# A change to a kernel

A Trainium2 kernel in Tile for eight cores. Each change is traced through the code before it is run; then its result is given, and at the end why.

## The inputs

From the reference program:

~~~python
kernel_name = 'mk_adj_resnorm_d1_adj_r2_177c25'
_drawn_inputs = setup_float32
def setup_float32(seed: int=0):
    np.random.seed(seed)
    _w = jnp.asarray
    def _rec_inputs():
        import jax
        import jax.numpy as jnp
        _gk = jax.random.key(0)
        x = -0.0002928 + 1 * jax.random.normal(jax.random.fold_in(_gk, 1), (4096, 256), jnp.float32)
        _a = jax.random.bernoulli(jax.random.fold_in(_gk, 2), 0.000976562, (4096, 4096))
        _a = jnp.logical_or(_a, jnp.eye(4096, dtype=bool))
        _af = _a.astype(jnp.float32)
        adj = _af
        return (x, adj)
    x, adj = _rec_inputs()
    def _L0_gnn_setup():
        import jax, jax.numpy as jnp
        import numpy as np
        N = 4096
        F_IN = 256
        F_OUT = 256
        DENSITY = 0.01
        key = jax.random.key(0)
        k_x, k_adj, k_w, k_b = jax.random.split(key, 4)
        input_features = jax.random.normal(k_x, (N, F_IN), dtype=jnp.float32)
        adj = (jax.random.uniform(k_adj, (N, N)) < DENSITY).astype(jnp.float32)
        idx = jnp.arange(N)
        adj = adj.at[idx, idx].set(1.0)
        W = jax.random.normal(k_w, (F_IN, F_OUT), dtype=jnp.float32) / np.sqrt(F_IN)
        b = jax.random.normal(k_b, (F_OUT,), dtype=jnp.float32) * 0.01
        return {'input_features': input_features, 'adj': adj, 'W': W, 'b': b}
    _L0_gnn_all = _L0_gnn_setup()
    _L0_gnn_in = {k: v for k, v in _L0_gnn_all.items() if k in ('W', 'b')}
    del _L0_gnn_all
    return {'x': x, 'adj': adj, 'L0_gnn_W': _L0_gnn_in['W'], 'L0_gnn_b': _L0_gnn_in['b']}
def setup_float32(seed=0):
    import zlib
    import numpy as np
    out = dict(_drawn_inputs(seed))
    spreads = {}
    factors = {'L0_gnn_b': 5.607}
    for name, (base, spread) in spreads.items():
        noise = np.random.default_rng([zlib.crc32(name.encode()), seed]).standard_normal(out[name].shape)
        drawn = base * np.exp(spread * noise) if base else spread * noise
        out[name] = jnp.asarray(drawn.astype(out[name].dtype))
    for name, factor in factors.items():
        out[name] = (out[name] * factor).astype(out[name].dtype)
    return out
def setup_inputs():
    return {k: jnp.asarray(v).astype(jnp.bfloat16) for k, v in setup_float32(0).items()}
~~~

## The kernel

This version passes the check below.

~~~python
import contextlib
import numpy as np
import concourse.bass as bass
from concourse import mybir
from concourse.libnrt import (
    PhysicalAddress,
    get_dma_mask_from_physical,
    logical_to_physical_core_id,
)
BF16 = mybir.dt.bfloat16
F32 = mybir.dt.float32
U32 = mybir.dt.uint32
ALU = mybir.AluOpType
ACTF = mybir.ActivationFunctionType
AX = mybir.AxisListType
ENG = mybir.EngineType
N, F = 4096, 256
ROWS = N // 8
XW = 2 * F + 2
YW = F + 2
def input_shard_spec():
    return {"adj": (("hbm", "core_a"), "core_b")}
def _phys(arm, rank):
    return logical_to_physical_core_id(
        arm.logical - arm.logical % 8 + rank, arm.node_id_4, trn_type="TRN2"
    )
def _target(arm, rank):
    phys = _phys(arm, rank)
    pa = PhysicalAddress.from_phys(phys)
    return dict(
        pid=pa.pnc,
        routing_id=pa.rid,
        dma_engine_mask=get_dma_mask_from_physical(arm.pa.phys, phys),
    )
def _incs(arm, rank):
    return bin(get_dma_mask_from_physical(_phys(arm, rank), arm.pa.phys)).count("1")
def _block(rank):
    return 4 * (rank % 2) + 2 * (rank // 4) + (rank // 2) % 2
def kernel(tc, ins, outs):
    nc = tc.nc
    x, adj = ins["x"], ins["adj"]
    W, b = ins["L0_gnn_W"], ins["L0_gnn_b"]
    out = outs[0]
    cst = np.zeros((128, 128 + 2 + 32), np.float32)
    cst[:, :128] = np.eye(128)
    for i in range(128):
        cst[i, 128 + i % 2] = 1.0
        cst[i, 130 + i % 32] = 1.0
    cst_dram = nc.inline_tensor(cst, name="cst_c")
    km_np = np.zeros((2, 128, 2), np.float32)
    km_np[0, :, 0] = 1.0
    km_np[1, :, 1] = 1.0
    km_dram = nc.inline_tensor(km_np, name="km_c")
    with (
        tc.sbuf_pool(name="sb", bufs=1) as sb,
        tc.sbuf_pool(name="jk", bufs=2) as jk,
        tc.psum_pool(name="ps", bufs=1) as psp,
    ):
        pid = nc.partition_id()
        k = (pid // 2) % 2
        is0 = pid == 0
        units = [(wh, r, s) for s in range(2) for r in range(2) for wh in range(2)]
        X, B, AT = {}, {}, {}
        for s in range(2):
            X[s] = sb.tile([128, 4, XW], BF16, name=f"X{s}")
            for r in range(2):
                AT[r, s] = sb.tile([128, 2, 4, 256], U32, name=f"AT{r}{s}")
        for u in units:
            B[u] = sb.tile([128, 8, 256], BF16, name="B%d%d%d" % u)
        def tl(nm, shape, dt=F32):
            return sb.tile(shape, dt, name=nm)
        cs = tl("cs", [128, cst.shape[1]])
        km = tl("km", [128, 2])
        sp = tl("sp", [128, 512])
        idb = tl("idb", [128, 128], BF16)
        qsel = tl("qsel", [128, 4], BF16)
        xres = tl("xres", [128, 4, F], BF16)
        Wt = tl("Wt", [128, 2, F], BF16)
        bb = tl("bb", [128, F], BF16)
        wz = tl("wz", [128, 512], BF16)
        eps = tl("eps", [128, 1])
        warm = tl("warm", [128, 1])
        pd = tl("pd", [128, 2, 8])
        pd2 = tl("pd2", [128, 2, 16])
        pdT = tl("pdT", [128, 32])
        pdr = tl("pdr", [128, 32])
        pdrT = tl("pdrT", [128, 32])
        pds = tl("pds", [128, 8])
        dsb = tl("dsb", [128, 128])
        dTs = tl("dTs", [16, 128])
        drv = tl("drv", [128, 128])
        rdeg = [tl(f"rdeg{r}", [128, 2]) for r in range(2)]
        psend = [tl(f"psend{r}", [128, 2, YW], BF16) for r in range(2)]
        prx = [tl(f"prx{r}", [128, 2, YW], BF16) for r in range(2)]
        gath = [tl(f"gath{m}", [128, 8, F], BF16) for m in range(4)]
        yo = [tl(f"yo{m}", [128, F], BF16) for m in range(4)]
        av = {}
        rows = adj[:, :].rearrange(
            "(v r g a) (q s w) -> v r s q a g w", v=2, r=2, g=8, a=32, q=4, s=2
        )
        for v in range(2):
            av[v, 0] = rows[v][0]
        for wh in range(2):
            off = (1 - k) * ROWS if wh == 0 else k * ROWS
            av[wh, 1] = adj[bass.ds(off + 256, 256), :].rearrange(
                "(g a) (q s w) -> s q a g w", g=8, a=32, q=4, s=2
            )
        xh = x[bass.ds(k * 2048, 2048), :].rearrange(
            "(q s t c e) f -> s q c t (e f)", q=4, s=2, t=4, c=32, e=2
        )
        def load_a(u, g0=0, g1=8, qs=range(4), eng=nc.sync):
            wh, r, s = u
            for q in qs:
                eng.dma_start(
                    out=B[u][32 * q : 32 * q + 32, g0:g1, :], in_=av[wh, r][s][q][:, g0:g1]
                )
        def load_xt(s, t, eng):
            eng.dma_start(out=X[s][:, t, 1 : 2 * F + 1], in_=xh[s][:, :, t, :])
        nc.vector.memset(wz[:], 0.0)
        for s in range(2):
            nc.vector.memset(X[s][:, :, 0 : XW : XW - 1], 1.0)
        nc.vector.memset(eps[:], 1e-5)
        nc.vector.memset(qsel[:], 0.0)
        for q in range(4):
            nc.vector.memset(qsel[32 * q : 32 * q + 32, q : q + 1], 1.0)
        nc.vector.memset(pd2[:], 0.0)
        nc.vector.memset(dsb[:], 0.0)
        nc.vector.memset(drv[:], 0.0)
        nc.vector.memset(sp[:], 0.0)
        ctx = contextlib.ExitStack()
        with ctx:
            ctx.enter_context(
                tc.manual_schedule(
                    engines={ENG.PE, ENG.DVE, ENG.Activation, ENG.Pool, ENG.SP}
                )
            )
            U = units
            load_xt(0, 0, nc.scalar)
            load_xt(0, 1, nc.scalar)
            nc.scalar.activation(warm[:], eps[:], ACTF.Sqrt, bias=eps[:, 0:1])
            load_xt(0, 2, nc.gpsimd)
            load_xt(0, 3, nc.gpsimd)
            nc.gpsimd.dma_start(
                out=km[:], in_=km_dram[bass.ds(k, 1), :, :].rearrange("o p c -> (o p) c")
            )
            load_a(U[0], 0, 4)
            load_a(U[0], 4, 8)
            load_a(U[1])
            load_a(U[2])
            load_a(U[3])
            for q in range(4):
                nc.sync.dma_start(
                    out=X[1][32 * q : 32 * q + 32, :, 1 : 2 * F + 1], in_=xh[1][q]
                )
            for u in U[4:]:
                load_a(u)
            nc.sync.dma_start(out=cs[:], in_=cst_dram[:, :])
            nc.sync.dma_start(out=Wt[:], in_=W[:, :].rearrange("(h p) f -> p h f", p=128))
            nc.sync.dma_start(out=bb[:], in_=b[:].partition_broadcast(128))
            own = (pid % 2) * 2048 + (pid // 4) * 1024 + k * 512
            xr = x[bass.ds(own, ROWS), :]
            nc.sync.dma_start(out=xres[:], in_=xr.rearrange("(m p) f -> p m f", p=128))
            accA = psp.tile([128, 2, 2, 512], F32, name="A")
            accB = [
                [psp.tile([128, 512], F32, name=f"B{wh}{m}") for m in range(2)] for wh in range(2)
            ]
            dps = accB[1][0][:, 272 : 272 + 8].rearrange("p (q k) -> p q k", k=2)
            started = set()
            def acc(u, m):
                return accA[:, u[0], m, :] if u[1] == 0 else accB[u[0]][m][:]
            def compare(u, g0=0, g1=8):
                v = B[u][:, g0:g1, :].rearrange("p g w -> p (g w)")
                nc.vector.tensor_scalar(v, v, 0.0, None, op0=ALU.not_equal)
            def transp(u, t0=0, t1=4, g0=0, g1=8):
                wh, r, s = u
                src = B[u][:].rearrange("p g w -> p (g w)").bitcast(U32)
                src = src.rearrange("p (g t c) -> p t g c", g=8, t=4)[:, t0:t1, g0:g1]
                dst = AT[r, s][:, wh].rearrange("p t (g a) -> p t g a", a=32)[:, t0:t1, g0:g1]
                if t1 - t0 == 1:
                    src, dst = src[:, 0], dst[:, 0]
                nc.vector.transpose(dst, src)
            def degact(r):
                v = AT[r, 0][:].rearrange("p v t i -> p v (t i)").bitcast(BF16)
                v = v.rearrange("p v (t i z) -> p t z v i", t=4, z=2)
                for t in range(4):
                    for z in range(2):
                        junk = jk.tile([128, 2, 256], BF16, name="junk")
                        n = 2 * t + z
                        nc.scalar.activation(
                            junk[:], v[:, t, z], ACTF.Copy, accum_out=pd[:, r, n : n + 1]
                        )
            def degpe(u):
                for kk in range(2):
                    for g in range(8):
                        nc.tensor.matmul(
                            dps[:, :, kk],
                            lhsT=B[u][:, g, 128 * kk : 128 * kk + 128],
                            rhs=qsel[:],
                            start=False,
                            stop=(u == units[7] and kk == 1 and g == 7),
                            skip_group_check=True,
                        )
            def mains(u, ms=(0, 1), ts=range(4)):
                wh, r, s = u
                for t in ts:
                    lv = AT[r, s][:, wh, t, :].bitcast(BF16)
                    lv = lv.rearrange("p (m i z) -> p z m i", m=2, z=2)
                    for z in range(2):
                        for m in ms:
                            st = (wh, r, m) not in started
                            started.add((wh, r, m))
                            nc.tensor.matmul(
                                acc(u, m)[:, z : z + F + 1],
                                lhsT=lv[:, z, m],
                                rhs=X[s][:, t, z * (F + 1) : (z + 1) * (F + 1)],
                                start=st,
                                stop=(s == 1 and t == 3 and z == 1),
                                skip_group_check=True,
                            )
            T = {}
            def tile1(nm, shape, dt=F32):
                T[nm] = sb.tile(shape, dt, name=nm)
                return T[nm]
            cc = ctx.enter_context(
                tc.collective(
                    replica_groups=[list(range(8))],
                    shared_outs=[pdr[:], drv[:], prx[0][:], prx[1][:]] + [t[:] for t in gath],
                    sems=8,
                )
            )
            def p_send(r):
                for arm in tc.SwitchCoreId([ENG.Pool], n=512):
                    sib = arm.logical % 8 ^ 2
                    cc.remote_dma(
                        prx[r][:], psend[r][:], remote_sem=cc.sems[6 + r], **_target(arm, sib)
                    )
                    cc.wait_inc(cc.sems[6 + r], _incs(arm, sib), acquire=[prx[r][:]])
            def own_acc(r):
                return accA[:, bass.ds(k, 1), :, :].rearrange("p o m f -> p (o m) f")
            def deg0_send():
                nc.vector.tensor_tensor(pd[:, 0, :], pd[:, 0, :], pd[:, 1, :], op=ALU.add)
                for v in range(2):
                    nc.vector.tensor_scalar(
                        pd2[:, v, 0:8], pd[:, 0, :], km[:, v : v + 1], None, op0=ALU.mult
                    )
                nc.vector.transpose(pdT[:], pd2[:].rearrange("p v n -> p (v n)"))
                inc = cc.remote_dma_broadcast_einops(
                    pdr[:], pdT[:], remote_sem=cc.sems[0], rearrange="R (S n) c -> S (R n) c"
                )
                cc.wait_inc(cc.sems[0], inc, acquire=[pdr[:]])
            def deg0_fold():
                nc.vector.transpose(pdrT[:], pdr[:])
                nc.vector.tensor_tensor(pds[:], pdrT[:, 0:8], pdrT[:, 16:24], op=ALU.add)
            def deg0_spread(dx):
                for n in range(4):
                    nc.tensor.matmul(
                        dx[:, 0:2],
                        lhsT=sp[:, 128 * n : 128 * n + 128],
                        rhs=pds[:, n:8:4],
                        start=(n == 0),
                        stop=(n == 3),
                        skip_group_check=True,
                    )
                nc.vector.reciprocal(rdeg[0][:], dx[:, 0:2])
            def deg1_pack():
                for v in range(2):
                    nc.scalar.activation(
                        dsb[:, 0:16].rearrange("p (q v k) -> p v q k", q=4, v=2)[:, v],
                        dps,
                        ACTF.Copy,
                        scale=km[:, v : v + 1],
                    )
            def deg1_flip(dx):
                nc.tensor.transpose(dx[:, 128:256], dsb[:], cs[:, 0:128])
                nc.scalar.copy(dTs[:], dx[0:16, 128:256])
                inc = cc.remote_dma_broadcast_einops(
                    drv[0:16, :], dTs[:], remote_sem=cc.sems[1], rearrange="R (S n) c -> S (R n) c"
                )
                cc.wait_inc(cc.sems[1], inc, acquire=[drv[0:16, :]])
            def deg1_recv(dx):
                nc.tensor.matmul(
                    dx[:, 4:6], lhsT=drv[:], rhs=cs[:, 128:130], start=True, stop=True
                )
                nc.vector.reciprocal(rdeg[1][:], dx[:, 4:6])
            def rowsum(r):
                r2 = tile1(f"r2{r}", [128, 2, 2])
                if r == 0:
                    nc.vector.tensor_tensor(
                        r2[:],
                        own_acc(0)[:, :, 0 : F + 2 : F + 1],
                        prx[0][:, :, 0 : F + 2 : F + 1],
                        op=ALU.add,
                    )
                else:
                    for m in range(2):
                        nc.vector.tensor_tensor(
                            r2[:, m],
                            accB[1][m][:, 0 : F + 2 : F + 1],
                            prx[1][:, m, 0 : F + 2 : F + 1],
                            op=ALU.add,
                        )
                nc.vector.reduce_sum(tile1(f"rs{r}", [128, 2])[:], r2[:], axis=AX.X)
            def yadd(m):
                r, mm = divmod(m, 2)
                src = own_acc(0)[:, mm, 1 : F + 1] if r == 0 else accB[1][mm][:, 1 : F + 1]
                nc.vector.tensor_tensor(
                    tile1(f"ybf{m}", [128, F], BF16)[:], src, prx[r][:, mm, 1 : F + 1], op=ALU.add
                )
            def flip(m, bankap):
                tp = bankap[:, 0:128].bitcast(BF16).rearrange("p (h i) -> p h i", h=2)
                for h in range(2):
                    nc.tensor.transpose(
                        tp[:, h, :], T[f"ybf{m}"][:, 128 * h : 128 * h + 128], idb[:]
                    )
                nc.scalar.copy(tile1(f"yT{m}", [128, 2, 128], BF16)[:], tp)
            def wmul(m, z):
                T[f"z{m}"] = z
                for h in range(2):
                    nc.tensor.matmul(
                        z,
                        lhsT=T[f"yT{m}"][:, h, :],
                        rhs=Wt[:, h, :],
                        start=(h == 0),
                        stop=(h == 1),
                        skip_group_check=True,
                    )
            def rd(m):
                return rdeg[m // 2][:, m % 2 : m % 2 + 1]
            def bias(m):
                nc.vector.scalar_tensor_tensor(
                    tile1(f"v{m}", [128, F])[:],
                    bb[:],
                    T[f"rs{m // 2}"][:, m % 2 : m % 2 + 1],
                    T[f"z{m}"],
                    op0=ALU.mult,
                    op1=ALU.add,
                )
            def resid(m):
                nc.vector.scalar_tensor_tensor(
                    tile1(f"u{m}", [128, F])[:],
                    T[f"v{m}"][:],
                    rd(m),
                    xres[:, m, :],
                    op0=ALU.mult,
                    op1=ALU.add,
                )
            def stats(m):
                nc.vector.bn_stats(tile1(f"st{m}", [128, 6])[:], T[f"u{m}"][:])
                nc.vector.bn_aggr(tile1(f"mv{m}", [128, 2])[:], T[f"st{m}"][:])
                nc.scalar.activation(
                    tile1(f"sd{m}", [128, 1])[:], T[f"mv{m}"][:, 1:2], ACTF.Sqrt, bias=eps[:, 0:1]
                )
            def norm(m):
                nc.vector.reciprocal(tile1(f"rstd{m}", [128, 1])[:], T[f"sd{m}"][:])
                nc.vector.tensor_scalar(
                    yo[m][:],
                    T[f"u{m}"][:],
                    T[f"mv{m}"][:, 0:1],
                    T[f"rstd{m}"][:, 0:1],
                    op0=ALU.subtract,
                    op1=ALU.mult,
                )
            def send(m):
                for arm in tc.SwitchCoreId([ENG.Pool], n=512):
                    rank = arm.logical % 8
                    if rank == 0:
                        cc.wait_entry_barrier(synchronizes=[gath[m][:]])
                        tot = sum(_incs(arm, o) for o in range(1, 8))
                        cc.wait_inc(cc.sems[2 + m], tot, acquire=[gath[m][:, 1:8]])
                    else:
                        cc.remote_dma(
                            gath[m][:, _block(rank)],
                            yo[m][:],
                            remote_sem=cc.sems[2 + m],
                            **_target(arm, 0),
                        )
            ov = out[:, :].rearrange("(b m p) f -> m p b f", b=8, m=4)
            for _ in range(8):
                nc.tensor.matmul(
                    accB[1][1][:],
                    lhsT=wz[:, 0:128],
                    rhs=wz[:],
                    start=True,
                    stop=True,
                    skip_group_check=True,
                )
            for g0 in (0, 4):
                compare(U[0], g0, g0 + 4)
                for t in range(4):
                    transp(U[0], t, t + 1, g0, g0 + 4)
                mains(U[0], (g0 // 4,))
            def prep(i):
                compare(U[i])
                transp(U[i], 0, 2)
                transp(U[i], 2, 4)
            for i in range(1, 4):
                prep(i)
                mains(U[i])
                if i % 2 == 1:
                    degact(i // 2)
            prep(4)
            degpe(U[4])
            mains(U[4])
            prep(5)
            degpe(U[5])
            mains(U[5])
            for m in range(2):
                nc.scalar.copy(
                    psend[0][:, m, :],
                    accA[:, bass.ds(1 - k, 1), m, 0:YW].rearrange("p o f -> p (o f)"),
                )
            p_send(0)
            prep(6)
            degpe(U[6])
            mains(U[6])
            deg0_send()
            prep(7)
            degpe(U[7])
            deg1_pack()
            nc.vector.tensor_copy(idb[:], cs[:, 0:128])
            for n in range(4):
                nc.gpsimd.tensor_copy(
                    sp[:, 128 * n + 64 * (n // 2) + n % 2 : 128 * n + 64 * (n // 2) + 64 : 2],
                    cs[:, 130:162],
                )
            deg0_fold()
            rowsum(0)
            yadd(0)
            yadd(1)
            A2 = psp.tile([128, 2, 2, 512], F32, name="A")
            zA, tA, dx, zB = A2[:, 0, 0, :], A2[:, 0, 1, :], A2[:, 1, 0, :], A2[:, 1, 1, :]
            for m in range(2):
                nc.scalar.copy(psend[1][:, m, :], accB[0][m][:, 0:YW])
            p_send(1)
            tB = [psp.tile([128, 512], F32, name=f"B0{m}")[:] for m in range(2)]
            mains(U[7], ts=range(0, 2))
            flip(0, tA)
            flip(1, tA[:, 128:256])
            deg1_flip(dx)
            deg0_spread(dx)
            mains(U[7], (0,), ts=range(2, 4))
            wmul(0, zA[:, 0:F])
            wmul(1, zA[:, F : 2 * F])
            mains(U[7], (1,), ts=range(2, 4))
            bias(0)
            bias(1)
            resid(0)
            resid(1)
            yadd(2)
            flip(2, tB[0])
            stats(0)
            stats(1)
            yadd(3)
            flip(3, tB[1])
            rowsum(1)
            deg1_recv(dx)
            wmul(2, zB[:, 0:F])
            wmul(3, zB[:, F : 2 * F])
            norm(0)
            norm(1)
            send(0)
            send(1)
            bias(2)
            bias(3)
            resid(2)
            resid(3)
            stats(2)
            stats(3)
            norm(2)
            send(2)
            norm(3)
            send(3)
            for m in range(4):
                nc.sync.dma_start(out=ov[m][:, 0], in_=yo[m][:], cond=is0)
                nc.sync.dma_start(out=ov[m][:, 1:8], in_=gath[m][:, 1:8], cond=is0)
~~~

## The check

Each version is built for the chip and then run in the instruction-level simulator with its race detector on. The run must end, and the outputs must be finite and agree with the reference within bounds. A version can fail by a data race, a semaphore race, a deadlock, NaN or inf, wrong values, a read of memory that it has not written, or a refusal by the build. The simulator fills memory that was never written with NaN and refuses most reads of bytes that still belong to an earlier tile. Tile gives a tile its slot at its first write; tiles of one tag take their slots in the order in which the code first writes them, while other ready work may be reordered; a deadlock over slots is found when the kernel is built.

## Change 1, to the kernel above

~~~diff
--- before.py
+++ after.py
@@ -18,6 +18,7 @@
 ROWS = N // 8
 XW = 2 * F + 2
 YW = F + 2
+YP = 384
 def input_shard_spec():
     return {"adj": (("hbm", "core_a"), "core_b")}
 def _phys(arm, rank):
@@ -41,11 +42,13 @@
     x, adj = ins["x"], ins["adj"]
     W, b = ins["L0_gnn_W"], ins["L0_gnn_b"]
     out = outs[0]
-    cst = np.zeros((128, 128 + 2 + 32), np.float32)
+    cst = np.zeros((128, 128 + 128 + 4 + 2), np.float32)
     cst[:, :128] = np.eye(128)
     for i in range(128):
-        cst[i, 128 + i % 2] = 1.0
-        cst[i, 130 + i % 32] = 1.0
+        for j in range(4):
+            cst[32 * j + (i % 64) // 2, 128 + i] = 1.0
+        cst[i, 256 + 2 * (i // 64) + i % 2] = 1.0
+        cst[i, 260 + i % 2] = 1.0
     cst_dram = nc.inline_tensor(cst, name="cst_c")
     km_np = np.zeros((2, 128, 2), np.float32)
     km_np[0, :, 0] = 1.0
@@ -56,66 +59,42 @@
         tc.sbuf_pool(name="jk", bufs=2) as jk,
         tc.psum_pool(name="ps", bufs=1) as psp,
     ):
-        pid = nc.partition_id()
-        k = (pid // 2) % 2
-        is0 = pid == 0
         units = [(wh, r, s) for s in range(2) for r in range(2) for wh in range(2)]
+        U = units
         X, B, AT = {}, {}, {}
         for s in range(2):
             X[s] = sb.tile([128, 4, XW], BF16, name=f"X{s}")
-            for r in range(2):
-                AT[r, s] = sb.tile([128, 2, 4, 256], U32, name=f"AT{r}{s}")
         for u in units:
             B[u] = sb.tile([128, 8, 256], BF16, name="B%d%d%d" % u)
+            AT[u] = sb.tile([128, 4, 256], U32, name="AT%d%d%d" % u)
         def tl(nm, shape, dt=F32):
             return sb.tile(shape, dt, name=nm)
         cs = tl("cs", [128, cst.shape[1]])
+        ident, spread, smask, par = cs[:, 0:128], cs[:, 128:256], cs[:, 256:260], cs[:, 260:262]
         km = tl("km", [128, 2])
-        sp = tl("sp", [128, 512])
         idb = tl("idb", [128, 128], BF16)
         qsel = tl("qsel", [128, 4], BF16)
         xres = tl("xres", [128, 4, F], BF16)
-        Wt = tl("Wt", [128, 2, F], BF16)
-        bb = tl("bb", [128, F], BF16)
+        Wt = tl("Wt", [128, 3, F], BF16)
         wz = tl("wz", [128, 512], BF16)
         eps = tl("eps", [128, 1])
         warm = tl("warm", [128, 1])
-        pd = tl("pd", [128, 2, 8])
-        pd2 = tl("pd2", [128, 2, 16])
+        pd = tl("pd", [128, 4, 8])
+        pd2 = tl("pd2", [128, 2, 2, 8])
         pdT = tl("pdT", [128, 32])
         pdr = tl("pdr", [128, 32])
         pdrT = tl("pdrT", [128, 32])
-        pds = tl("pds", [128, 8])
+        pdm = tl("pdm", [128, 2, 4, 4])
+        dg0 = tl("dg0", [128, 2])
         dsb = tl("dsb", [128, 128])
         dTs = tl("dTs", [16, 128])
         drv = tl("drv", [128, 128])
         rdeg = [tl(f"rdeg{r}", [128, 2]) for r in range(2)]
         psend = [tl(f"psend{r}", [128, 2, YW], BF16) for r in range(2)]
-        prx = [tl(f"prx{r}", [128, 2, YW], BF16) for r in range(2)]
+        prx = [tl(f"prx{r}", [128, 2, YP], BF16) for r in range(2)]
+        ybf = [tl(f"ybf{m}", [128, YP], BF16) for m in range(4)]
         gath = [tl(f"gath{m}", [128, 8, F], BF16) for m in range(4)]
         yo = [tl(f"yo{m}", [128, F], BF16) for m in range(4)]
-        av = {}
-        rows = adj[:, :].rearrange(
-            "(v r g a) (q s w) -> v r s q a g w", v=2, r=2, g=8, a=32, q=4, s=2
-        )
-        for v in range(2):
-            av[v, 0] = rows[v][0]
-        for wh in range(2):
-            off = (1 - k) * ROWS if wh == 0 else k * ROWS
-            av[wh, 1] = adj[bass.ds(off + 256, 256), :].rearrange(
-                "(g a) (q s w) -> s q a g w", g=8, a=32, q=4, s=2
-            )
-        xh = x[bass.ds(k * 2048, 2048), :].rearrange(
-            "(q s t c e) f -> s q c t (e f)", q=4, s=2, t=4, c=32, e=2
-        )
-        def load_a(u, g0=0, g1=8, qs=range(4), eng=nc.sync):
-            wh, r, s = u
-            for q in qs:
-                eng.dma_start(
-                    out=B[u][32 * q : 32 * q + 32, g0:g1, :], in_=av[wh, r][s][q][:, g0:g1]
-                )
-        def load_xt(s, t, eng):
-            eng.dma_start(out=X[s][:, t, 1 : 2 * F + 1], in_=xh[s][:, :, t, :])
         nc.vector.memset(wz[:], 0.0)
         for s in range(2):
             nc.vector.memset(X[s][:, :, 0 : XW : XW - 1], 1.0)
@@ -123,10 +102,13 @@
         nc.vector.memset(qsel[:], 0.0)
         for q in range(4):
             nc.vector.memset(qsel[32 * q : 32 * q + 32, q : q + 1], 1.0)
-        nc.vector.memset(pd2[:], 0.0)
         nc.vector.memset(dsb[:], 0.0)
         nc.vector.memset(drv[:], 0.0)
-        nc.vector.memset(sp[:], 0.0)
+        for r in range(2):
+            nc.vector.memset(prx[r][:, :, YW:YP], 0.0)
+        for m in range(4):
+            nc.vector.memset(ybf[m][:, YW:YP], 0.0)
+        nc.vector.memset(Wt[:, 2, :], 0.0)
         ctx = contextlib.ExitStack()
         with ctx:
             ctx.enter_context(
@@ -134,32 +116,40 @@
                     engines={ENG.PE, ENG.DVE, ENG.Activation, ENG.Pool, ENG.SP}
                 )
             )
-            U = units
-            load_xt(0, 0, nc.scalar)
-            load_xt(0, 1, nc.scalar)
+            rows = adj[:, :].rearrange(
+                "(v r g a) (q s w) -> v r s q a g w", v=2, r=2, g=8, a=32, q=4, s=2
+            )
+            av = {(v, 0): rows[v][0] for v in range(2)}
+            def load_a(u):
+                wh, r, s = u
+                for q in range(4):
+                    nc.sync.dma_start(out=B[u][32 * q : 32 * q + 32], in_=av[wh, r][s][q])
+            def half_x(pid):
+                return x[bass.ds(((pid // 2) % 2) * 2048, 2048), :].rearrange(
+                    "(q s t c e) f -> s q c t (e f)", q=4, s=2, t=4, c=32, e=2
+                )
+            def load_xt(s, t, eng, xh):
+                eng.dma_start(out=X[s][:, t, 1 : 2 * F + 1], in_=xh[s][:, :, t, :])
+            load_a(U[0])
+            pa = nc.scalar.partition_id()
+            ka = (pa // 2) % 2
+            load_xt(0, 0, nc.scalar, half_x(pa))
             nc.scalar.activation(warm[:], eps[:], ACTF.Sqrt, bias=eps[:, 0:1])
-            load_xt(0, 2, nc.gpsimd)
-            load_xt(0, 3, nc.gpsimd)
-            nc.gpsimd.dma_start(
-                out=km[:], in_=km_dram[bass.ds(k, 1), :, :].rearrange("o p c -> (o p) c")
-            )
-            load_a(U[0], 0, 4)
-            load_a(U[0], 4, 8)
+            pg = nc.gpsimd.partition_id()
+            xg = half_x(pg)
+            for t in range(1, 4):
+                load_xt(0, t, nc.gpsimd, xg)
             load_a(U[1])
-            load_a(U[2])
-            load_a(U[3])
-            for q in range(4):
-                nc.sync.dma_start(
-                    out=X[1][32 * q : 32 * q + 32, :, 1 : 2 * F + 1], in_=xh[1][q]
-                )
-            for u in U[4:]:
+            pid = nc.sync.partition_id()
+            k = (pid // 2) % 2
+            is0 = pid == 0
+            for wh in range(2):
+                off = (1 - k) * ROWS if wh == 0 else k * ROWS
+                av[wh, 1] = adj[bass.ds(off + 256, 256), :].rearrange(
+                    "(g a) (q s w) -> s q a g w", g=8, a=32, q=4, s=2
+                )
+            for u in U[2:]:
                 load_a(u)
-            nc.sync.dma_start(out=cs[:], in_=cst_dram[:, :])
-            nc.sync.dma_start(out=Wt[:], in_=W[:, :].rearrange("(h p) f -> p h f", p=128))
-            nc.sync.dma_start(out=bb[:], in_=b[:].partition_broadcast(128))
-            own = (pid % 2) * 2048 + (pid // 4) * 1024 + k * 512
-            xr = x[bass.ds(own, ROWS), :]
-            nc.sync.dma_start(out=xres[:], in_=xr.rearrange("(m p) f -> p m f", p=128))
             accA = psp.tile([128, 2, 2, 512], F32, name="A")
             accB = [
                 [psp.tile([128, 512], F32, name=f"B{wh}{m}") for m in range(2)] for wh in range(2)
@@ -168,26 +158,25 @@
             started = set()
             def acc(u, m):
                 return accA[:, u[0], m, :] if u[1] == 0 else accB[u[0]][m][:]
-            def compare(u, g0=0, g1=8):
-                v = B[u][:, g0:g1, :].rearrange("p g w -> p (g w)")
+            def compare(u):
+                v = B[u][:].rearrange("p g w -> p (g w)")
                 nc.vector.tensor_scalar(v, v, 0.0, None, op0=ALU.not_equal)
             def transp(u, t0=0, t1=4, g0=0, g1=8):
-                wh, r, s = u
                 src = B[u][:].rearrange("p g w -> p (g w)").bitcast(U32)
                 src = src.rearrange("p (g t c) -> p t g c", g=8, t=4)[:, t0:t1, g0:g1]
-                dst = AT[r, s][:, wh].rearrange("p t (g a) -> p t g a", a=32)[:, t0:t1, g0:g1]
+                dst = AT[u][:].rearrange("p t (g a) -> p t g a", a=32)[:, t0:t1, g0:g1]
                 if t1 - t0 == 1:
                     src, dst = src[:, 0], dst[:, 0]
                 nc.vector.transpose(dst, src)
-            def degact(r):
-                v = AT[r, 0][:].rearrange("p v t i -> p v (t i)").bitcast(BF16)
-                v = v.rearrange("p v (t i z) -> p t z v i", t=4, z=2)
+            def degact(u, i):
+                v = AT[u][:].rearrange("p t i -> p (t i)").bitcast(BF16)
+                v = v.rearrange("p (t i z) -> p t z i", t=4, z=2)
                 for t in range(4):
                     for z in range(2):
-                        junk = jk.tile([128, 2, 256], BF16, name="junk")
+                        junk = jk.tile([128, 256], BF16, name="junk")
                         n = 2 * t + z
                         nc.scalar.activation(
-                            junk[:], v[:, t, z], ACTF.Copy, accum_out=pd[:, r, n : n + 1]
+                            junk[:], v[:, t, z], ACTF.Copy, accum_out=pd[:, i, n : n + 1]
                         )
             def degpe(u):
                 for kk in range(2):
@@ -197,13 +186,13 @@
                             lhsT=B[u][:, g, 128 * kk : 128 * kk + 128],
                             rhs=qsel[:],
                             start=False,
-                            stop=(u == units[7] and kk == 1 and g == 7),
+                            stop=(u == U[7] and kk == 1 and g == 7),
                             skip_group_check=True,
                         )
             def mains(u, ms=(0, 1), ts=range(4)):
                 wh, r, s = u
                 for t in ts:
-                    lv = AT[r, s][:, wh, t, :].bitcast(BF16)
+                    lv = AT[u][:, t, :].bitcast(BF16)
                     lv = lv.rearrange("p (m i z) -> p z m i", m=2, z=2)
                     for z in range(2):
                         for m in ms:
@@ -232,46 +221,47 @@
                 for arm in tc.SwitchCoreId([ENG.Pool], n=512):
                     sib = arm.logical % 8 ^ 2
                     cc.remote_dma(
-                        prx[r][:], psend[r][:], remote_sem=cc.sems[6 + r], **_target(arm, sib)
+                        prx[r][:, :, 0:YW], psend[r][:], remote_sem=cc.sems[6 + r],
+                        **_target(arm, sib),
                     )
                     cc.wait_inc(cc.sems[6 + r], _incs(arm, sib), acquire=[prx[r][:]])
-            def own_acc(r):
-                return accA[:, bass.ds(k, 1), :, :].rearrange("p o m f -> p (o m) f")
             def deg0_send():
-                nc.vector.tensor_tensor(pd[:, 0, :], pd[:, 0, :], pd[:, 1, :], op=ALU.add)
-                for v in range(2):
-                    nc.vector.tensor_scalar(
-                        pd2[:, v, 0:8], pd[:, 0, :], km[:, v : v + 1], None, op0=ALU.mult
-                    )
-                nc.vector.transpose(pdT[:], pd2[:].rearrange("p v n -> p (v n)"))
+                nc.vector.tensor_tensor(pd[:, 0:2], pd[:, 0:2], pd[:, 2:4], op=ALU.add)
+                nc.vector.tensor_tensor(
+                    pd2[:].rearrange("p v r n -> p v (r n)"),
+                    pd[:, 0:2, :].rearrange("p r n -> p (r n)")[:, None, :].to_broadcast([128, 2, 16]),
+                    km[:, :, None].to_broadcast([128, 2, 16]),
+                    op=ALU.mult,
+                )
+                nc.vector.transpose(pdT[:], pd2[:].rearrange("p v r n -> p (v r n)"))
                 inc = cc.remote_dma_broadcast_einops(
                     pdr[:], pdT[:], remote_sem=cc.sems[0], rearrange="R (S n) c -> S (R n) c"
                 )
                 cc.wait_inc(cc.sems[0], inc, acquire=[pdr[:]])
             def deg0_fold():
                 nc.vector.transpose(pdrT[:], pdr[:])
-                nc.vector.tensor_tensor(pds[:], pdrT[:, 0:8], pdrT[:, 16:24], op=ALU.add)
             def deg0_spread(dx):
-                for n in range(4):
-                    nc.tensor.matmul(
-                        dx[:, 0:2],
-                        lhsT=sp[:, 128 * n : 128 * n + 128],
-                        rhs=pds[:, n:8:4],
-                        start=(n == 0),
-                        stop=(n == 3),
-                        skip_group_check=True,
-                    )
-                nc.vector.reciprocal(rdeg[0][:], dx[:, 0:2])
+                nc.tensor.matmul(
+                    dx[:, 0:32], lhsT=spread, rhs=pdrT[:], start=True, stop=True,
+                    skip_group_check=True,
+                )
+                nc.vector.tensor_tensor(
+                    pdm[:],
+                    dx[:, 0:32].rearrange("p (a m n) -> p m a n", a=4, m=2),
+                    smask[:, None, None, :].to_broadcast([128, 2, 4, 4]),
+                    op=ALU.mult,
+                )
+                nc.vector.reduce_sum(dg0[:], pdm[:].rearrange("p m a n -> p m (a n)"), axis=AX.X)
+                nc.vector.reciprocal(rdeg[0][:], dg0[:])
             def deg1_pack():
-                for v in range(2):
-                    nc.scalar.activation(
-                        dsb[:, 0:16].rearrange("p (q v k) -> p v q k", q=4, v=2)[:, v],
-                        dps,
-                        ACTF.Copy,
-                        scale=km[:, v : v + 1],
-                    )
+                nc.vector.tensor_tensor(
+                    dsb[:, 0:16].rearrange("p (q v k) -> p q v k", q=4, v=2),
+                    dps[:, :, None, :].to_broadcast([128, 4, 2, 2]),
+                    km[:, None, :, None].to_broadcast([128, 4, 2, 2]),
+                    op=ALU.mult,
+                )
             def deg1_flip(dx):
-                nc.tensor.transpose(dx[:, 128:256], dsb[:], cs[:, 0:128])
+                nc.tensor.transpose(dx[:, 128:256], dsb[:], ident)
                 nc.scalar.copy(dTs[:], dx[0:16, 128:256])
                 inc = cc.remote_dma_broadcast_einops(
                     drv[0:16, :], dTs[:], remote_sem=cc.sems[1], rearrange="R (S n) c -> S (R n) c"
@@ -279,67 +269,49 @@
                 cc.wait_inc(cc.sems[1], inc, acquire=[drv[0:16, :]])
             def deg1_recv(dx):
                 nc.tensor.matmul(
-                    dx[:, 4:6], lhsT=drv[:], rhs=cs[:, 128:130], start=True, stop=True
-                )
-                nc.vector.reciprocal(rdeg[1][:], dx[:, 4:6])
-            def rowsum(r):
-                r2 = tile1(f"r2{r}", [128, 2, 2])
+                    dx[:, 64:66], lhsT=drv[:], rhs=par, start=True, stop=True,
+                    skip_group_check=True,
+                )
+                nc.vector.reciprocal(rdeg[1][:], dx[:, 64:66])
+            def evict(m):
+                r, mm = divmod(m, 2)
                 if r == 0:
-                    nc.vector.tensor_tensor(
-                        r2[:],
-                        own_acc(0)[:, :, 0 : F + 2 : F + 1],
-                        prx[0][:, :, 0 : F + 2 : F + 1],
-                        op=ALU.add,
+                    src = accA[:, bass.ds(ka, 1), mm, 0:YW].rearrange("p o f -> p (o f)")
+                else:
+                    src = accB[1][mm][:, 0:YW]
+                nc.scalar.copy(ybf[m][:, 0:YW], src)
+            def flip_p(m, tp):
+                r, mm = divmod(m, 2)
+                for h in range(3):
+                    nc.tensor.matmul(
+                        tp[:, 128 * h : 128 * h + 128],
+                        lhsT=prx[r][:, mm, 128 * h : 128 * h + 128],
+                        rhs=idb[:], start=(h == 0), stop=False, skip_group_check=True,
                     )
-                else:
-                    for m in range(2):
-                        nc.vector.tensor_tensor(
-                            r2[:, m],
-                            accB[1][m][:, 0 : F + 2 : F + 1],
-                            prx[1][:, m, 0 : F + 2 : F + 1],
-                            op=ALU.add,
-                        )
-                nc.vector.reduce_sum(tile1(f"rs{r}", [128, 2])[:], r2[:], axis=AX.X)
-            def yadd(m):
-                r, mm = divmod(m, 2)
-                src = own_acc(0)[:, mm, 1 : F + 1] if r == 0 else accB[1][mm][:, 1 : F + 1]
-                nc.vector.tensor_tensor(
-                    tile1(f"ybf{m}", [128, F], BF16)[:], src, prx[r][:, mm, 1 : F + 1], op=ALU.add
-                )
-            def flip(m, bankap):
-                tp = bankap[:, 0:128].bitcast(BF16).rearrange("p (h i) -> p h i", h=2)
-                for h in range(2):
-                    nc.tensor.transpose(
-                        tp[:, h, :], T[f"ybf{m}"][:, 128 * h : 128 * h + 128], idb[:]
+            def flip_o(m, tp):
+                for h in range(3):
+                    nc.tensor.matmul(
+                        tp[:, 128 * h : 128 * h + 128],
+                        lhsT=ybf[m][:, 128 * h : 128 * h + 128],
+                        rhs=idb[:], start=False, stop=(h == 2), skip_group_check=True,
                     )
-                nc.scalar.copy(tile1(f"yT{m}", [128, 2, 128], BF16)[:], tp)
+                nc.scalar.copy(tile1(f"yT{m}", [128, YP], BF16)[:], tp[:, 0:YP])
             def wmul(m, z):
                 T[f"z{m}"] = z
-                for h in range(2):
+                for h in range(3):
                     nc.tensor.matmul(
                         z,
-                        lhsT=T[f"yT{m}"][:, h, :],
+                        lhsT=T[f"yT{m}"][:, 128 * h : 128 * h + 128],
                         rhs=Wt[:, h, :],
                         start=(h == 0),
-                        stop=(h == 1),
+                        stop=(h == 2),
                         skip_group_check=True,
                     )
-            def rd(m):
-                return rdeg[m // 2][:, m % 2 : m % 2 + 1]
-            def bias(m):
-                nc.vector.scalar_tensor_tensor(
-                    tile1(f"v{m}", [128, F])[:],
-                    bb[:],
-                    T[f"rs{m // 2}"][:, m % 2 : m % 2 + 1],
-                    T[f"z{m}"],
-                    op0=ALU.mult,
-                    op1=ALU.add,
-                )
             def resid(m):
                 nc.vector.scalar_tensor_tensor(
                     tile1(f"u{m}", [128, F])[:],
-                    T[f"v{m}"][:],
-                    rd(m),
+                    T[f"z{m}"],
+                    rdeg[m // 2][:, m % 2 : m % 2 + 1],
                     xres[:, m, :],
                     op0=ALU.mult,
                     op1=ALU.add,
@@ -384,87 +356,96 @@
                     stop=True,
                     skip_group_check=True,
                 )
-            for g0 in (0, 4):
-                compare(U[0], g0, g0 + 4)
-                for t in range(4):
-                    transp(U[0], t, t + 1, g0, g0 + 4)
-                mains(U[0], (g0 // 4,))
-            def prep(i):
-                compare(U[i])
-                transp(U[i], 0, 2)
+            compare(U[0])
+            for t in range(4):
+                transp(U[0], t, t + 1)
+                mains(U[0], ts=[t])
+            degact(U[0], 0)
+            compare(U[1])
+            nc.gpsimd.tensor_copy(warm[0:1, :], B[U[1]][0:1, 0, 0:1])
+            for t in range(4):
+                load_xt(1, t, nc.gpsimd, xg)
+            nc.gpsimd.dma_start(
+                out=km[:],
+                in_=km_dram[bass.ds((pg // 2) % 2, 1), :, :].rearrange("o p c -> (o p) c"),
+            )
+            nc.gpsimd.dma_start(out=cs[:], in_=cst_dram[:, :])
+            bv = b[:].rearrange("(o f) -> o f", o=1)
+            nc.gpsimd.dma_start(out=Wt[1:128, 0, :], in_=W[0:127, :])
+            nc.gpsimd.dma_start(out=Wt[:, 1, :], in_=W[127:255, :])
+            nc.gpsimd.dma_start(out=Wt[0:1, 2, :], in_=W[255:256, :])
+            nc.gpsimd.dma_start(out=Wt[0:1, 0, :], in_=bv)
+            nc.gpsimd.dma_start(out=Wt[1:2, 2, :], in_=bv)
+            own = (pg % 2) * 2048 + (pg // 4) * 1024 + ((pg // 2) % 2) * 512
+            nc.gpsimd.dma_start(
+                out=xres[:], in_=x[bass.ds(own, ROWS), :].rearrange("(m p) f -> p m f", p=128)
+            )
+            transp(U[1], 0, 2)
+            for i in range(1, 6):
+                compare(U[i + 1])
                 transp(U[i], 2, 4)
-            for i in range(1, 4):
-                prep(i)
+                if i >= 4:
+                    degpe(U[i])
                 mains(U[i])
-                if i % 2 == 1:
-                    degact(i // 2)
-            prep(4)
-            degpe(U[4])
-            mains(U[4])
-            prep(5)
-            degpe(U[5])
-            mains(U[5])
+                if i < 4:
+                    degact(U[i], i)
+                transp(U[i + 1], 0, 2)
             for m in range(2):
                 nc.scalar.copy(
                     psend[0][:, m, :],
-                    accA[:, bass.ds(1 - k, 1), m, 0:YW].rearrange("p o f -> p (o f)"),
+                    accA[:, bass.ds(1 - ka, 1), m, 0:YW].rearrange("p o f -> p (o f)"),
                 )
             p_send(0)
-            prep(6)
+            evict(0)
+            evict(1)
             degpe(U[6])
-            mains(U[6])
+            compare(U[7])
+            nc.vector.tensor_copy(idb[:], ident)
             deg0_send()
-            prep(7)
+            transp(U[6], 2, 4)
+            mains(U[6], ts=[0, 1])
             degpe(U[7])
             deg1_pack()
-            nc.vector.tensor_copy(idb[:], cs[:, 0:128])
-            for n in range(4):
-                nc.gpsimd.tensor_copy(
-                    sp[:, 128 * n + 64 * (n // 2) + n % 2 : 128 * n + 64 * (n // 2) + 64 : 2],
-                    cs[:, 130:162],
-                )
-            deg0_fold()
-            rowsum(0)
-            yadd(0)
-            yadd(1)
             A2 = psp.tile([128, 2, 2, 512], F32, name="A")
-            zA, tA, dx, zB = A2[:, 0, 0, :], A2[:, 0, 1, :], A2[:, 1, 0, :], A2[:, 1, 1, :]
+            tp = [A2[:, 0, 0, :], A2[:, 0, 1, :]]
+            dx, zA = A2[:, 1, 0, :], A2[:, 1, 1, :]
+            mains(U[6], ts=[2, 3])
             for m in range(2):
                 nc.scalar.copy(psend[1][:, m, :], accB[0][m][:, 0:YW])
             p_send(1)
-            tB = [psp.tile([128, 512], F32, name=f"B0{m}")[:] for m in range(2)]
-            mains(U[7], ts=range(0, 2))
-            flip(0, tA)
-            flip(1, tA[:, 128:256])
+            zB = [psp.tile([128, 512], F32, name=f"B0{m}")[:, 0:F] for m in range(2)]
+            transp(U[7], g1=4)
+            transp(U[7], g0=4)
             deg1_flip(dx)
+            for m in range(2):
+                flip_p(m, tp[m])
+                flip_o(m, tp[m])
+            mains(U[7], (0,))
+            evict(2)
+            deg0_fold()
             deg0_spread(dx)
-            mains(U[7], (0,), ts=range(2, 4))
             wmul(0, zA[:, 0:F])
+            resid(0)
             wmul(1, zA[:, F : 2 * F])
-            mains(U[7], (1,), ts=range(2, 4))
-            bias(0)
-            bias(1)
-            resid(0)
             resid(1)
-            yadd(2)
-            flip(2, tB[0])
+            mains(U[7], (1,))
+            evict(3)
+            flip_p(2, tp[0])
+            flip_o(2, tp[0])
+            flip_p(3, tp[1])
+            deg1_recv(dx)
             stats(0)
             stats(1)
-            yadd(3)
-            flip(3, tB[1])
-            rowsum(1)
-            deg1_recv(dx)
-            wmul(2, zB[:, 0:F])
-            wmul(3, zB[:, F : 2 * F])
+            flip_o(3, tp[1])
+            wmul(2, zB[0])
+            wmul(3, zB[1])
             norm(0)
+            send(0)
             norm(1)
-            send(0)
             send(1)
-            bias(2)
-            bias(3)
             resid(2)
+            stats(2)
             resid(3)
-            stats(2)
             stats(3)
             norm(2)
             send(2)
~~~

### Trace

1. Hunks in order.
- `YP = 384` is new.
- `cst` becomes 262 columns wide, holding ident, spread, smask and par.
- `AT` is split per unit.
- `sp`, `bb` and `pds` go. `pdm`, `dg0` and `ybf` come.
- `Wt` gains a third block, and `prx` rows grow to 384.
- Pad memsets are added for `prx`, `ybf` and `Wt[:, 2, :]`.
- Partition ids are now taken per engine.
- Loads move between the SP and Pool queues.
- `degact` works per unit.
- The deg0 and deg1 arithmetic is rewritten.
- `rowsum`, `yadd`, `flip` and `bias` are replaced by `evict`, `flip_p`, `flip_o` and a three-block `wmul`.
- The schedule is reordered. `tp`, `dx` and `zA` sit in tag A, and `zB` in tags B00 and B01.

2. Does each register value stay on its own engine?
- `ka` comes from `nc.scalar.partition_id()` and is used in `nc.scalar.copy` in `evict` and in the psend copies.
- `pg` feeds only `nc.gpsimd.dma_start`: `xg`, km and `own`.
- `k` and `is0` feed `nc.sync` only: `av[wh, 1]` and the final `cond=is0`.
- `load_a(U[0])` and `load_a(U[1])` use `av[v, 0]`, which needs no id. U[2] = (0,1,0) is loaded after `av[wh, 1]` exists.
- No DVE instruction uses a dynamic slice any more.

3. Are all columns of `pd` written?
- `degact(U[0], 0)` runs first, then the loop's `if i < 4` gives i = 1, 2, 3. Each call writes n = 0..7.
- The view has 4\*256\*2 = 2048 bf16, split as (t i z). `v[:, t, z]` is [128,256] and matches `junk`.
- `pd[:, 0:2] += pd[:, 2:4]` yields U0+U2 and U1+U3, so the two rows together hold all four units. All is written before `deg0_send`.

4. Deg0 layout.
- `pd2` is [v, r, n], so column 16v+8r+n.
- After the 32x32 transposes, partition 32j+16v+8r+n belongs to destination S = 2j+v, as before. The former zero half now carries r = 1.
- At the receiver, `pdrT[32j+c, 16R'+8r+n]` holds the data, with R' the sender's parity.
- `spread[K, i]` is 1 where K%32 = (i%64)//2, so `dx[i, col]` sums over j for c = (i%64)//2.
- The view `(a m n)` has col = 8a+4m+n, with a covering R' and r.
- `smask` keeps n = 2(i//64)+i%2. For i = 67 this is n = 3 and c = 1. The old `sp` for n = 3 put c = 1 at 64+1+2 = 67, which agrees. For i = 0, n = 0 and c = 0. For i = 127, n = 3 and c = 31.
- m = 0, 1 corresponds to old columns n and n+4. The value is the same.

5. Are these operands legal?
- `pdm` takes `dx` from PSUM and `smask` from SBUF: one PSUM tensor, three free dims.
- `deg1_pack` takes `dps` from PSUM with free strides (2,0,1), and km with (0,1,0). It is also one PSUM input with three free dims.
- The PSUM page of the Trainium skill says that VectorE may take at most one tensor input from PSUM, and both obey.
- All inputs start at partition 0, so the two-SBUF-input quadrant hazard does not arise. The values match the old two activations.

6. Bias folding.
- z = 0 writes acc columns 0..256 with the one in column 0. z = 1 writes columns 1..257 with the one in column 257.
- So columns 0 and 257 are the partial row sums, and 1..256 are y.
- Contraction rows 0..127 use `Wt[0]` = b and `Wt[1:128, 0]` = W[0:127].
- Rows 128..255 use W[127:255].
- Row 256 uses W[255], and row 257 uses b.
- Rows 258..383 meet the zero of `memset(Wt[:, 2, :], 0.0)`. The inputs there are zeros too, from the pads of `prx` and `ybf`, so no NaN enters. The row sums are small counts and survive bf16.

7. Does the prx pad meet the remote write?
- The remote write targets `prx[r][:, :, 0:YW]`, bytes 0..515 of a 768-byte row. The pad is 516..767.
- `acquire=[prx[r][:]]` covers the whole tile, so the readers in `flip_p` wait behind it and behind the memset.
- The source `psend` is [128,2,258], the same shape as the destination. The increments are unchanged.

8. Written bits in the flips.
- `flip_p(m)` at h = 0 starts and clears the bank. h = 1, 2 hit clear bits and overwrite.
- `flip_o` uses start=False on all three and adds.
- 384 fp32 is 1536 bytes, inside one bank. Does another start fall in that bank in between? tp[0], tp[1], dx and zA are four distinct banks. Between `flip_p(3, tp[1])` and `flip_o(3, tp[1])` the only start is that of `deg1_recv(dx)`, in bank dx.
- In dx, the transpose at 128:256 is complete before the start at 0:32. A start clears bits and not data, so `dTs` is safe.
- `wmul(1)` starts in zA after group 0 has stopped, and the `resid(0)` read is ordered against it by bank.

9. Dps accumulates without start in accB[1][0].
- The first start there is `mains(U[3])` at i = 3. `degpe(U[4])` comes at i = 4, so bits 272..279 are clear and its first writes overwrite.
- Later `mains` into that bank is U[7], already in `started`. `deg1_pack` follows `degpe(U[7])` and precedes `mains(U[7], (0,))`.
- The bank is never restarted in between.

10. Slots.
- A2 is first written by `deg1_flip`. The last accA accesses are the psend[0] copies and `evict(0)`, `evict(1)`, all earlier in the code.
- B00 and B01 are first rewritten by `wmul(2)` and `wmul(3)`. The last readers are the psend[1] copies, after `mains(U[6], ts=[2, 3])`.
- The release waits point backwards.

11. Preparation order.
- `transp(U[1], 0, 2)` precedes the loop. At i = 1: compare U2, transp U1 2..4, mains U1, transp U2 0..2. At i = 3: compare U4, transp U3, mains U3, degact, transp U4. At i = 5: compare U6, transp U5, mains U5, transp U6 0..2.
- Afterwards U7 is compared and U6's second half is transposed before any `mains(U[6])`.
- U7 is transposed by g halves over all t before `mains(U[7])`. Patterns keep three free dims.

12. Can the queues lock?
- Pool's small copy into `warm` waits for `compare(U[1])`, which needs only SP's loads. The X[1] and constant DMAs follow it, before `p_send(0)`.
- DVE needs `cs` for idb and km for pd2. Both are issued on Pool ahead of `p_send(0)` and its remote waits.
- PE's `flip_p(0)` waits for Pool's first receive, whose sender needs only U5. Pool's second `p_send` needs U6, which PE issues before the flips.
- `deg1_flip` lies before the PE waits on prx, so drv is always produced.
- The final sends depend on norms that need no later Pool work. No cycle is seen.

13. Are the pieces of `Wt`, `cs` and `xres` written before their first read?
- `wmul(0)` reads all three blocks after the five DMAs, and Tile places those waits. `xres` reads follow likewise.
- All four copied dtypes match. The Pool copy touches SBUF only.
- The builder's acceptance of `nc.scalar.partition_id()` is not shown.
- Space: `AT` keeps 32 KiB in total and the larger tiles add only a few KiB, far from the limit.

14. Weighing. Nothing found breaks order, layout or legality. The riskiest new access is the three-block flip over the padded `prx`, closed by `nc.vector.memset(prx[r][:, :, YW:YP], 0.0)` together with the acquire of the whole tile. A smaller doubt is the builder's view of the per-engine ids and broadcast views. The forecast is a pass.

Verdict before the run: it passes the check (chance of passing: 82 in 100).

### Result

The version was refused by the build.

~~~text
AssertionError: expected contiguous dims after the partition dim: ap=[[768, 128], [384, 2], [1, 258]]
~~~

## Trying a fix

The message rejects an access pattern whose dims after the partition are not contiguous: `[[768, 128], [384, 2], [1, 258]]`. Change 1 made `prx` rows YP = 384 wide, so a partition holds 2*384 = 768 elements. `p_send` now names `prx[r][:, :, 0:YW]`: two runs of 258, 384 apart, with a gap of 126. Before, `prx[r][:]` had step 258 and count 258. The `psend` side still has that shape, so the destination is the refused operand. The remote DMA needs one contiguous run per partition, while `flip_p` needs written, finite values in columns 258 to 383. Giving `psend` the same padded rows supplies both: its pads are zeroed once, and whole 768-element rows are sent. The eviction copies must then stop at YW. No other remote send slices its rows.

~~~diff
--- before.py
+++ after.py
@@ -91,5 +91,5 @@
         drv = tl("drv", [128, 128])
         rdeg = [tl(f"rdeg{r}", [128, 2]) for r in range(2)]
-        psend = [tl(f"psend{r}", [128, 2, YW], BF16) for r in range(2)]
+        psend = [tl(f"psend{r}", [128, 2, YP], BF16) for r in range(2)]
         prx = [tl(f"prx{r}", [128, 2, YP], BF16) for r in range(2)]
         ybf = [tl(f"ybf{m}", [128, YP], BF16) for m in range(4)]
@@ -106,5 +106,5 @@
         nc.vector.memset(drv[:], 0.0)
         for r in range(2):
-            nc.vector.memset(prx[r][:, :, YW:YP], 0.0)
+            nc.vector.memset(psend[r][:, :, YW:YP], 0.0)
         for m in range(4):
             nc.vector.memset(ybf[m][:, YW:YP], 0.0)
@@ -222,5 +222,5 @@
                     sib = arm.logical % 8 ^ 2
                     cc.remote_dma(
-                        prx[r][:, :, 0:YW], psend[r][:], remote_sem=cc.sems[6 + r],
+                        prx[r][:], psend[r][:], remote_sem=cc.sems[6 + r],
                         **_target(arm, sib),
                     )
@@ -393,5 +393,5 @@
             for m in range(2):
                 nc.scalar.copy(
-                    psend[0][:, m, :],
+                    psend[0][:, m, 0:YW],
                     accA[:, bass.ds(1 - ka, 1), m, 0:YW].rearrange("p o f -> p (o f)"),
                 )
@@ -412,5 +412,5 @@
             mains(U[6], ts=[2, 3])
             for m in range(2):
-                nc.scalar.copy(psend[1][:, m, :], accB[0][m][:, 0:YW])
+                nc.scalar.copy(psend[1][:, m, 0:YW], accB[0][m][:, 0:YW])
             p_send(1)
             zB = [psp.tile([128, 512], F32, name=f"B0{m}")[:, 0:F] for m in range(2)]
~~~

Both operands are now whole tiles of shape [128, 2, 384], contiguous after the partition. The sender's zero pads arrive with the data, and the acquire covers every column that `flip_p` reads. Removing the `prx` memset leaves no local write under the larger remote write. `psend` grows by 504 bytes per partition per tile, and the increments stay tied to the engine mask. The main risk is a later fault that the early refusal hid, such as a broadcast view or an ordering in the new tail. Chance of passing: 82 in 100.

The patched version passed the check.

The run confirms that whole padded rows pass the check; it was not run on a chip. The patch cures the fault for the check and keeps the three-block flip. It gives up a lean transfer: 252 zeros travel per partition. An unpadded `prx` copied into a padded local tile would also give the remote DMA a contiguous operand; that form was not run. "No other remote send slices its rows" holds only where a row means one block: `gath[m][:, _block(rank)]` takes one of the eight blocks of a partition, which is one run of 256.

## Why change 1 failed

The deciding rule comes from the message: in `cc.remote_dma`, an SBUF operand's dims after the partition dim must be contiguous. Equal shapes on both sides do not supply that. Before the change both operands of the `cc.remote_dma` in `p_send` were whole tiles whose block step equalled the block's length, and that protected the call.

On a chip. The build refuses this version, so no program exists and nothing reaches a chip.

The trace in hindsight. Step 7 went wrong. It quoted the destination `prx[r][:, :, 0:YW]`, worked out bytes 0..515 of a 768-byte row, and closed on "the same shape as the destination" and on the acquire. It assumed that equal shapes suffice and never compared steps. Its byte counts are right for one m block; a partition holds two such blocks, so the pad of the first parts the two runs of data. The other remote operands, `gath[m][:, _block(rank)]`, `yo[m][:]`, `pdr[:]`, `pdT[:]`, `dTs[:]` and `drv[0:16, :]`, each leave one unbroken run per partition.

Step 5 tested operand legality for the vector instructions only. Step 14 named the flip that reads the padded `prx` as the riskiest access, not the remote write into it, and closed it on the memset and the acquire, which concern contents and order. Its statement that nothing found breaks layout or legality rested on a check that was never made for the remote operand, and its forecast of a pass was false. Its other doubt, per-engine ids and broadcast views, was not the cause: the patched version leaves those lines alone and passes.

To carry over. When a change pads a tile that is an operand of `cc.remote_dma`, write out the [step, count] pairs of the sliced operand and check that the dims after the partition dim still form one contiguous run. If the whole padded row is sent instead, check that the source's pad is written and that the copies into it stop at the data.
